# Expert phase: first-layer weights, first-layer bias and second-layer bias joined in one SBUF tensor, one Vector copy per block, and expert numbers read one block ahead

A Trainium2 kernel in raw Bass, reviewed for correctness before it was run.

## The reference

~~~python
import numpy as np
import jax
import jax.numpy as jnp
def _softmax(x, axis=-1):
    return jax.nn.softmax(x, axis=axis)
def _gelu(x):
    return jax.nn.gelu(x, approximate=True)
def _silu(x):
    return jax.nn.silu(x)
def _sigmoid(x):
    return jax.nn.sigmoid(x)
def _layernorm(x, axis=-1, eps=1e-05):
    m = jnp.mean(x, axis=axis, keepdims=True)
    v = jnp.var(x, axis=axis, keepdims=True)
    return (x - m) / jnp.sqrt(v + eps)
def _scatter_add(tgt, idx, src, axis=0):
    return tgt.at[idx].add(src)
def _segment_sum(src, seg, n):
    return jax.ops.segment_sum(src, seg, n)
kernel_name = 'mk_xattn_ffn_d2_seqx_r8_4cc5ed'
def setup_inputs(seed: int=0):
    np.random.seed(seed)
    _w = jnp.asarray
    def _rec_inputs():
        import jax
        import jax.numpy as jnp
        _rk = jax.random.key(seed)
        x = -0.0002928 + 1 * jax.random.normal(jax.random.fold_in(_rk, 1), (32, 128, 128), jnp.float32)
        _lenS = 128 - jax.random.randint(jax.random.fold_in(_rk, 7), (32,), 0, max(1, 128 // 4) + 1, jnp.int32)
        _lenS2 = 128 - jax.random.randint(jax.random.fold_in(_rk, 8), (32,), 0, max(1, 128 // 4) + 1, jnp.int32)
        _ctx_1024P = jax.random.normal(jax.random.fold_in(_rk, 11), (32, 16, 128), jnp.float32)
        _ctx_1024c = jax.random.dirichlet(jax.random.fold_in(_rk, 511), 0.3 * jnp.ones((16,), jnp.float32), (32, 128))
        _ctx_1024t = jnp.einsum('bsk,bkd->bsd', _ctx_1024c, _ctx_1024P)
        _ctx_1024t = _ctx_1024t * jax.lax.rsqrt(jnp.mean(jnp.square(_ctx_1024t)) + 1e-12) * 0.953939
        ctx_1024 = -1.39393e-06 + 0.999914 * (_ctx_1024t + 0.3 * jax.random.normal(jax.random.fold_in(_rk, 611), (32, 128, 128), jnp.float32))
        _validS = jnp.arange(128)[None, :] < _lenS[:, None]
        _validS2 = jnp.arange(128)[None, :] < _lenS2[:, None]
        _causal = jnp.tril(jnp.ones((128, 128), dtype=bool))
        mask_BxSxS2_ik1 = jnp.where(jnp.broadcast_to(_validS2[:, None, :], (32, 128, 128)), 1, 0).astype(jnp.int32)
        return (x, ctx_1024, mask_BxSxS2_ik1)
    x, ctx_1024, mask_BxSxS2_ik1 = _rec_inputs()
    def _L0_xattn_setup():
        import jax, jax.numpy as jnp
        import numpy as np
        import math
        D_MODEL = 128
        N_HEADS = 16
        D_K = D_MODEL // N_HEADS
        ROPE_BASE = 10000.0
        def rope_cos_sin(seq_len, d_k, base=ROPE_BASE, dtype=jnp.float32):
            inv_freq = 1.0 / base ** (jnp.arange(0, d_k, 2, dtype=dtype) / d_k)
            pos = jnp.arange(seq_len, dtype=dtype)
            freqs = jnp.outer(pos, inv_freq)
            return (jnp.cos(freqs), jnp.sin(freqs))
        def apply_rope(x, cos, sin):
            x1 = x[..., 0::2]
            x2 = x[..., 1::2]
            c = cos[None, None]
            s = sin[None, None]
            r1 = x1 * c - x2 * s
            r2 = x1 * s + x2 * c
            return jnp.stack([r1, r2], axis=-1).reshape(x.shape)
        key = jax.random.key(seed)
        ks = jax.random.split(key, 7)
        B, T = (2, 256)
        scale = 1.0 / math.sqrt(D_MODEL)
        return {'query': jax.random.normal(ks[0], (B, T, D_MODEL), jnp.float32), 'key': jax.random.normal(ks[1], (B, T, D_MODEL), jnp.float32), 'value': jax.random.normal(ks[2], (B, T, D_MODEL), jnp.float32), 'Wq': jax.random.normal(ks[3], (D_MODEL, D_MODEL), jnp.float32) * scale, 'Wk': jax.random.normal(ks[4], (D_MODEL, D_MODEL), jnp.float32) * scale, 'Wv': jax.random.normal(ks[5], (D_MODEL, D_MODEL), jnp.float32) * scale, 'Wo': jax.random.normal(ks[6], (D_MODEL, D_MODEL), jnp.float32) * scale}
    _L0_xattn_all = _L0_xattn_setup()
    _L0_xattn_in = {k: v for k, v in _L0_xattn_all.items() if k in ('Wq', 'Wk', 'Wv', 'Wo')}
    del _L0_xattn_all
    def _L0_ffn_setup():
        import jax, jax.numpy as jnp
        import numpy as np
        EPS = 1e-05
        def _quantize(W):
            gamma = jnp.mean(jnp.abs(W))
            return jnp.clip(jnp.round(W / (gamma + EPS)), -1.0, 1.0)
        key = jax.random.key(seed)
        k_x, k_w1, k_b1, k_w2, k_b2 = jax.random.split(key, 5)
        n_embd = 128
        d_ff = 4 * n_embd
        B, S = (4, 512)
        bound1 = 1.0 / np.sqrt(n_embd)
        bound2 = 1.0 / np.sqrt(d_ff)
        x = jax.random.normal(k_x, (B, S, n_embd), dtype=jnp.float32)
        W1 = jax.random.uniform(k_w1, (d_ff, n_embd), jnp.float32, -bound1, bound1)
        b1 = jax.random.uniform(k_b1, (d_ff,), jnp.float32, -bound1, bound1)
        W2 = jax.random.uniform(k_w2, (n_embd, d_ff), jnp.float32, -bound2, bound2)
        b2 = jax.random.uniform(k_b2, (n_embd,), jnp.float32, -bound2, bound2)
        return {'x': x, 'W1': W1, 'b1': b1, 'W2': W2, 'b2': b2}
    _L0_ffn_all = _L0_ffn_setup()
    _L0_ffn_in = {k: v for k, v in _L0_ffn_all.items() if k in ('W1', 'b1', 'W2', 'b2')}
    del _L0_ffn_all
    def _L1_xattn_setup():
        import jax, jax.numpy as jnp
        import numpy as np
        E = 128
        HQ = 16
        HK = 4
        D = E // HQ
        G = HQ // HK
        KVE = D * HK
        B = 2
        N = 256
        LN_EPS = 1e-05
        def _xavier(k, fan_out, fan_in):
            std = np.sqrt(2.0 / (fan_in + fan_out)).astype(np.float32)
            return jax.random.normal(k, (fan_out, fan_in), jnp.float32) * std
        key = jax.random.key(seed)
        ks = jax.random.split(key, 8)
        return {'query': jax.random.normal(ks[0], (B, N, E), jnp.float32), 'key': jax.random.normal(ks[1], (B, N, E), jnp.float32), 'value': jax.random.normal(ks[2], (B, N, E), jnp.float32), 'adj': jax.random.randint(ks[3], (B, N, N), 0, 2, jnp.int32), 'Wq': _xavier(ks[4], E, E), 'bq': jnp.zeros((E,), jnp.float32), 'Wk': _xavier(ks[5], KVE, E), 'bk': jnp.zeros((KVE,), jnp.float32), 'Wv': _xavier(ks[6], KVE, E), 'bv': jnp.zeros((KVE,), jnp.float32), 'Wo': _xavier(ks[7], E, E), 'bo': jnp.zeros((E,), jnp.float32), 'ln_g': jnp.ones((E,), jnp.float32), 'ln_b': jnp.zeros((E,), jnp.float32)}
    _L1_xattn_all = _L1_xattn_setup()
    _L1_xattn_in = {k: v for k, v in _L1_xattn_all.items() if k in ('Wq', 'bq', 'Wk', 'bk', 'Wv', 'bv', 'Wo', 'bo', 'ln_g', 'ln_b')}
    del _L1_xattn_all
    def _L1_ffn_setup():
        import jax, jax.numpy as jnp
        import numpy as np
        NUM_EXPERTS = 8
        IN_FEATURES = 128
        HIDDEN_FEATURES = 512
        GATE_DIM = 16
        EPS = 0.0001
        key = jax.random.key(seed)
        ks = jax.random.split(key, 7)
        hidden_states = jax.random.normal(ks[0], (1, 256, IN_FEATURES), dtype=jnp.float32)
        wg_red = jax.random.normal(ks[1], (GATE_DIM, IN_FEATURES), dtype=jnp.float32) * 0.02
        wg = jax.random.normal(ks[2], (NUM_EXPERTS, GATE_DIM), dtype=jnp.float32)
        w1 = jax.random.uniform(ks[3], (NUM_EXPERTS, IN_FEATURES, HIDDEN_FEATURES), dtype=jnp.float32)
        b1 = jax.random.uniform(ks[4], (NUM_EXPERTS, HIDDEN_FEATURES), dtype=jnp.float32)
        w2 = jax.random.uniform(ks[5], (NUM_EXPERTS, HIDDEN_FEATURES, IN_FEATURES), dtype=jnp.float32)
        b2 = jax.random.uniform(ks[6], (NUM_EXPERTS, IN_FEATURES), dtype=jnp.float32)
        return {'hidden_states': hidden_states, 'wg_red': wg_red, 'wg': wg, 'w1': w1, 'b1': b1, 'w2': w2, 'b2': b2}
    _L1_ffn_all = _L1_ffn_setup()
    _L1_ffn_in = {k: v for k, v in _L1_ffn_all.items() if k in ('wg_red', 'wg', 'w1', 'b1', 'w2', 'b2')}
    del _L1_ffn_all
    return {'x': x, 'ctx_1024': ctx_1024, 'mask_BxSxS2_ik1': mask_BxSxS2_ik1, 'L0_xattn_Wq': _L0_xattn_in['Wq'], 'L0_xattn_Wk': _L0_xattn_in['Wk'], 'L0_xattn_Wv': _L0_xattn_in['Wv'], 'L0_xattn_Wo': _L0_xattn_in['Wo'], 'L0_ffn_W1': _L0_ffn_in['W1'], 'L0_ffn_b1': _L0_ffn_in['b1'], 'L0_ffn_W2': _L0_ffn_in['W2'], 'L0_ffn_b2': _L0_ffn_in['b2'], 'L1_xattn_Wq': _L1_xattn_in['Wq'], 'L1_xattn_bq': _L1_xattn_in['bq'], 'L1_xattn_Wk': _L1_xattn_in['Wk'], 'L1_xattn_bk': _L1_xattn_in['bk'], 'L1_xattn_Wv': _L1_xattn_in['Wv'], 'L1_xattn_bv': _L1_xattn_in['bv'], 'L1_xattn_Wo': _L1_xattn_in['Wo'], 'L1_xattn_bo': _L1_xattn_in['bo'], 'L1_xattn_ln_g': _L1_xattn_in['ln_g'], 'L1_xattn_ln_b': _L1_xattn_in['ln_b'], 'L1_ffn_wg_red': _L1_ffn_in['wg_red'], 'L1_ffn_wg': _L1_ffn_in['wg'], 'L1_ffn_w1': _L1_ffn_in['w1'], 'L1_ffn_b1': _L1_ffn_in['b1'], 'L1_ffn_w2': _L1_ffn_in['w2'], 'L1_ffn_b2': _L1_ffn_in['b2']}
def reference(x, ctx_1024, mask_BxSxS2_ik1, L0_xattn_Wq, L0_xattn_Wk, L0_xattn_Wv, L0_xattn_Wo, L0_ffn_W1, L0_ffn_b1, L0_ffn_W2, L0_ffn_b2, L1_xattn_Wq, L1_xattn_bq, L1_xattn_Wk, L1_xattn_bk, L1_xattn_Wv, L1_xattn_bv, L1_xattn_Wo, L1_xattn_bo, L1_xattn_ln_g, L1_xattn_ln_b, L1_ffn_wg_red, L1_ffn_wg, L1_ffn_w1, L1_ffn_b1, L1_ffn_w2, L1_ffn_b2):
    import jax
    import jax.numpy as jnp
    def _L0_xattn_ref(query, key, value, Wq, Wk, Wv, Wo):
        import jax, jax.numpy as jnp
        import numpy as np
        import math
        D_MODEL = 128
        N_HEADS = 16
        D_K = D_MODEL // N_HEADS
        ROPE_BASE = 10000.0
        def rope_cos_sin(seq_len, d_k, base=ROPE_BASE, dtype=jnp.float32):
            inv_freq = 1.0 / base ** (jnp.arange(0, d_k, 2, dtype=dtype) / d_k)
            pos = jnp.arange(seq_len, dtype=dtype)
            freqs = jnp.outer(pos, inv_freq)
            return (jnp.cos(freqs), jnp.sin(freqs))
        def apply_rope(x, cos, sin):
            x1 = x[..., 0::2]
            x2 = x[..., 1::2]
            c = cos[None, None]
            s = sin[None, None]
            r1 = x1 * c - x2 * s
            r2 = x1 * s + x2 * c
            return jnp.stack([r1, r2], axis=-1).reshape(x.shape)
        B, Tq, _ = query.shape
        Tk = key.shape[1]
        Q = (query @ Wq.T).reshape(B, Tq, N_HEADS, D_K).transpose(0, 2, 1, 3)
        K = (key @ Wk.T).reshape(B, Tk, N_HEADS, D_K).transpose(0, 2, 1, 3)
        V = (value @ Wv.T).reshape(B, Tk, N_HEADS, D_K).transpose(0, 2, 1, 3)
        cos_q, sin_q = rope_cos_sin(Tq, D_K)
        cos_k, sin_k = rope_cos_sin(Tk, D_K)
        Q = apply_rope(Q, cos_q, sin_q)
        K = apply_rope(K, cos_k, sin_k)
        scores = jnp.einsum('bhqd,bhkd->bhqk', Q, K) / math.sqrt(D_K)
        attn = jax.nn.softmax(scores, axis=-1)
        out = jnp.einsum('bhqk,bhkd->bhqd', attn, V)
        out = out.transpose(0, 2, 1, 3).reshape(B, Tq, D_MODEL)
        return out @ Wo.T
    def _L0_ffn_ref(x, W1, b1, W2, b2):
        import jax, jax.numpy as jnp
        import numpy as np
        EPS = 1e-05
        def _quantize(W):
            gamma = jnp.mean(jnp.abs(W))
            return jnp.clip(jnp.round(W / (gamma + EPS)), -1.0, 1.0)
        Wq1 = _quantize(W1)
        Wq2 = _quantize(W2)
        h = jax.nn.relu(jnp.einsum('bsd,fd->bsf', x, Wq1) + b1)
        out = jnp.einsum('bsf,df->bsd', h, Wq2) + b2
        return out
    def _L1_xattn_ref(query, key, value, adj, Wq, bq, Wk, bk, Wv, bv, Wo, bo, ln_g, ln_b):
        import jax, jax.numpy as jnp
        import numpy as np
        E = 128
        HQ = 16
        HK = 4
        D = E // HQ
        G = HQ // HK
        KVE = D * HK
        B = 2
        N = 256
        LN_EPS = 1e-05
        def _xavier(k, fan_out, fan_in):
            std = np.sqrt(2.0 / (fan_in + fan_out)).astype(np.float32)
            return jax.random.normal(k, (fan_out, fan_in), jnp.float32) * std
        b, n, _ = query.shape
        q = query @ Wq.T + bq
        k = key @ Wk.T + bk
        v = value @ Wv.T + bv
        q = q.reshape(b, n, HQ, D).transpose(0, 2, 1, 3) / np.float32(np.sqrt(D))
        q = q.reshape(b, HK, G, n, D).transpose(0, 2, 1, 3, 4)
        k = k.reshape(b, n, HK, D).transpose(0, 2, 1, 3)
        v = v.reshape(b, n, HK, D).transpose(0, 2, 1, 3)
        sim = jnp.einsum('bghnd,bhsd->bghns', q, k)
        causal = jnp.tril(jnp.ones((n, n), bool))
        mask = causal[None, None, None, :, :] & (adj != 0)[:, None, None, :, :]
        neg = jnp.finfo(sim.dtype).min
        sim = jnp.where(mask, sim, neg)
        attn = jax.nn.softmax(sim, axis=-1)
        out = jnp.einsum('bghns,bhsd->bghnd', attn, v)
        out = out.transpose(0, 3, 2, 1, 4).reshape(b, n, E)
        mu = out.mean(-1, keepdims=True)
        var = jnp.mean(jnp.square(out - mu), -1, keepdims=True)
        out = (out - mu) / jnp.sqrt(var + LN_EPS) * ln_g + ln_b
        return out @ Wo.T + bo
    def _L1_ffn_ref(hidden_states, wg_red, wg, w1, b1, w2, b2):
        import jax, jax.numpy as jnp
        import numpy as np
        NUM_EXPERTS = 8
        IN_FEATURES = 128
        HIDDEN_FEATURES = 512
        GATE_DIM = 16
        EPS = 0.0001
        b, t, c = hidden_states.shape
        x = hidden_states.reshape(-1, c)
        xr = x @ wg_red.T
        wg_unit = wg / jnp.maximum(jnp.linalg.norm(wg, axis=1, keepdims=True), EPS)
        logits = xr @ wg_unit.T
        gates = jax.nn.softmax(logits, axis=1)
        indices_s = jnp.argmax(gates, axis=1)
        scores = jnp.max(gates, axis=1)
        E = wg.shape[0]
        out = jnp.zeros_like(x)
        for e in range(E):
            mask = (indices_s == e).astype(x.dtype)[:, None]
            h = jax.nn.gelu(x @ w1[e] + b1[e], approximate=False)
            out = out + mask * (h @ w2[e] + b2[e])
        out = out * scores[:, None]
        return out.reshape(b, t, c)
    x = x + _L0_xattn_ref(_layernorm(x, axis=-1), ctx_1024, ctx_1024, L0_xattn_Wq, L0_xattn_Wk, L0_xattn_Wv, L0_xattn_Wo)
    x = x + _L0_ffn_ref(_layernorm(x, axis=-1), L0_ffn_W1, L0_ffn_b1, L0_ffn_W2, L0_ffn_b2)
    x = x + _L1_xattn_ref(_layernorm(x, axis=-1), ctx_1024, ctx_1024, mask_BxSxS2_ik1, L1_xattn_Wq, L1_xattn_bq, L1_xattn_Wk, L1_xattn_bk, L1_xattn_Wv, L1_xattn_bv, L1_xattn_Wo, L1_xattn_bo, L1_xattn_ln_g, L1_xattn_ln_b)
    x = x + _L1_ffn_ref(_layernorm(x, axis=-1), L1_ffn_wg_red, L1_ffn_wg, L1_ffn_w1, L1_ffn_b1, L1_ffn_w2, L1_ffn_b2)
    return x
_drawn_inputs = setup_inputs
def setup_inputs(seed=0):
    import zlib
    import numpy as np
    out = dict(_drawn_inputs(seed))
    spreads = {'L1_xattn_bq': (0.0, 0.8),
     'L1_xattn_bk': (0.0, 0.8),
     'L1_xattn_bv': (0.0, 0.8),
     'L1_xattn_bo': (0.0, 0.8),
     'L1_xattn_ln_g': (1.0, 0.6),
     'L1_xattn_ln_b': (0.0, 0.8)}
    factors = {'L0_ffn_b1': 7.748,
     'L0_ffn_b2': 8.0,
     'L1_xattn_Wq': 8.0,
     'L1_xattn_Wk': 8.0,
     'L1_xattn_Wv': 5.888,
     'L1_xattn_Wo': 5.828,
     'L1_ffn_b1': 8.0,
     'L1_ffn_w2': 2.752,
     'L1_ffn_b2': 8.0}
    for name, (base, spread) in spreads.items():
        noise = np.random.default_rng([zlib.crc32(name.encode()), seed]).standard_normal(out[name].shape)
        drawn = base * np.exp(spread * noise) if base else spread * noise
        out[name] = jnp.asarray(drawn.astype(out[name].dtype))
    for name, factor in factors.items():
        out[name] = (out[name] * factor).astype(out[name].dtype)
    return out
~~~

## The kernel before

This version passed the check below.

Parts that the change does not touch are left out, as marked.

~~~python
from contextlib import ExitStack
from functools import partial
import numpy as np
import concourse.bass as bass
from concourse import mybir
ALU = mybir.AluOpType
ACT = mybir.ActivationFunctionType
AX = mybir.AxisListType
F32 = mybir.dt.float32
BF16 = mybir.dt.bfloat16
F16 = mybir.dt.float16
I32 = mybir.dt.int32
B, S, D = 32, 128, 128
HEADS, DK = 16, 8
KV1 = 4
FF = 512
FC = FF // 128
EXPERTS, GATE = 8, 16
QUARTERS = 4
HQ = HEADS // QUARTERS
PAIR = 2 * S
PAIRS = B // 2
BODY = 6
AHEAD = 8
START = -4
EARLY = 8
NB = (B - AHEAD) // BODY
QSLOT = (0, 0, 1, 0, 1, 2)
KSLOT = (0, 1, 0, 2, 1, 0)
SLOTS = len(QSLOT)
SLOT_ORDER = (0, 1, 2, 4, 3, 5)
ONES = float(np.uint32(0x3F803F80).view(np.float32))
STRIDE = 8
MAXROW = SLOTS
TILE = 64
VW = DK + 1
VCOL = 32
HALF = VCOL // 2
GROUPS = ((0, 2), (2, 8), (8, 16), (16, 20), (20, 24), (24, 28), (28, 32))
SCALE = float(1.0 / np.sqrt(np.float32(DK)))
MASKED = -float(2.0 ** 100)
LN_EPS = 1e-5
RW = 2 * D + 4
SCORE_AT, TOKEN_AT = 2 * D, 2 * D + 1
TOKENS = B * S
BLOCKS = B + EXPERTS - 1
DUMMIES = BLOCKS - B
REGION = TOKENS + 128
TURNS = 3
LAST = B + 6
BIG_ROUND = 12582912.0
def build(nc, a, out):
    ctx = ExitStack()
    with ctx:
        def sb(name, shape, dt=F32):
            return ctx.enter_context(nc.sbuf_tensor(name, shape, dt))
        sems = {}
        def sem(name):
            if name not in sems:
                sems[name] = ctx.enter_context(nc.semaphore(name))
# ... lines 61 to 63 left out
        SCORE = ctx.enter_context(nc.psum_tensor("score", [128, 2, 512], F32))
        SCORET = ctx.enter_context(nc.psum_tensor("scoreT", [128, 2, 512], F32))
        bank = [SCORE[:, 0, :], SCORE[:, 1, :], SCORET[:, 0, :], SCORET[:, 1, :]]
        bank += [ctx.enter_context(nc.psum_tensor(f"bank{i}", [128, 512], F32)) for i in range(4, 8)]
        PVOUT = bank[4]
        MAXT = bank[7][:, 264:328].bitcast(BF16)
        XNT, VAL = bank[5][:, 0:PAIR], bank[5][:, PAIR:2 * PAIR]
        HEADED = bank[5][:, 0:HEADS * HALF]
        QK = bank[6]
        OUTT, OUTP, OUTX = bank[7][:, 0:128], bank[7][:, 136:264], bank[7][:, 128:264]
        SUMS, FOLD = bank[7][:, 328:330], bank[7][:, 376:512]
        RANKS = bank[4][:, 256:256 + 2 * EXPERTS]
        BASE = bank[6][:, PAIR:PAIR + 2 * EXPERTS]
        XR = sb("XR", [128, B, RW])
        X = XR[:, :, D:2 * D]
        LX = XR[:, :, D - EXPERTS:2 * D]
        LOGITS = XR[:, :, D - EXPERTS:D]
        eye = sb("eye", [128, 128])
        eyeb = sb("eyeb", [128, 128], BF16)
        ones = sb("ones", [128, 128])
        warm = sb("warm", [128, 1])
        negI = sb("negI", [128, 128], BF16)
        upper = sb("upper", [128, 128], BF16)
        cosT = sb("cosT", [128, 128])
        sinT = sb("sinT", [128, 128])
        W0 = sb("W0", [128, 6, 128])
        W1Q = sb("W1Q", [128, 128])
        W1K = sb("W1K", [128, 128])
        W1V = sb("W1V", [128, 32])
        W1X = sb("W1X", [128, EXPERTS + 128])
        W1OT = sb("W1OT", [128, 128])
        W1G = sb("W1G", [128, EXPERTS + 128])
        lnb = sb("lnb", [128, 128])
        bob = sb("bob", [128, 128])
        bias1 = sb("bias1", [128, EXPERTS + 128])
        Wcp = sb("Wcp", [128, EXPERTS])
        Wc = sb("Wc", [128, EXPERTS])
        cols = sb("cols", [128, 8])
        rowsb = sb("rowsb", [128, 3, 128])
        F1 = sb("F1", [128, FF])
        F1b = sb("F1b", [128, FC])
        F2 = sb("F2", [128, FC, 128])
        M1b = sb("M1b", [128, EXPERTS, FC])
        WGR = sb("WGR", [GATE, 128])
        wgr = sb("wgr", [EXPERTS, GATE])
        M1 = sb("M1", [128, EXPERTS, FF])
        M2 = sb("M2", [128, EXPERTS, FC, 128])
        M2b = sb("M2b", [128, EXPERTS, 128])
        rank = sb("rank", [128, EXPERTS])
        ctxT = [sb(f"ctxT{i}", [128, PAIR]) for i in range(3)]
        adj = [sb(f"adj{i}", [128, 2, 128], I32) for i in range(3)]
        mask = sb("mask", [128, BODY, 128], BF16)
        swapped = sb("swapped", [128, BODY, 128], BF16)
        xst = sb("xst", [128, B, 6])
        xmv = sb("xmv", [128, B, 2])
        xrs = sb("xrs", [128, B])
        powers = sb("powers", [128, 9])
        xn = sb("xn", [128, 2, 128])
        xnT = sb("xnT", [128, PAIR])
        xsh = sb("xsh", [128, B])
        xsd = sb("xsd", [128, B])
        rotA = [sb(f"rotA{i}", [128, PAIR]) for i in range(2)]
        rotB = [sb(f"rotB{i}", [128, PAIR]) for i in range(2)]
        full = [sb(f"full{i}", [128, PAIR]) for i in range(2)]
        rest = [sb(f"rest{i}", [128, PAIR]) for i in range(2)]
        pieces = [sb(f"pieces{i}", [128, 2 * 3, PAIR], BF16) for i in range(3)]
        stack = [sb(f"stack{i}", [128, HEADS // 2, 2, PAIR], BF16) for i in range(3)]
        Qs = [s[:, :, 0, :] for s in stack]
        Ks = [s[:, :, 1, :] for s in stack]
        Vc = sb("Vc", [128, BODY, HEADS * VCOL])
        negmax = sb("negmax", [128, 2, 2, HEADS // 2])
        negrest = sb("negrest", [128, 2, HEADS // 2])
        negp = sb("negp", [128, 2, DK, HEADS // 2], BF16)
        negpT = [sb(f"negpT{i}", [128, 128], BF16) for i in range(2)]
        P32 = sb("P32", [128, QUARTERS, 512])
        outs = sb("outs", [128, 2, 128])
        rden = sb("rden", [128, HEADS])
        onorm = sb("onorm", [128, 128])
        ostat = sb("ostat", [128, 6])
        omv = sb("omv", [128, BODY, 2])
        orstd = sb("orstd", [128, BODY])
        oT = sb("oT", [128, 128])
        fxn = sb("fxn", [128, 2, 2, 128])
        fstats = sb("fstats", [128, 2, 2, 6])
        fmv = sb("fmv", [128, 2, 2, 2])
        frstd = sb("frstd", [128, 2, 2])
        fxnT = sb("fxnT", [128, 2, PAIR])
        hT = sb("hT", [128, 2, FC, PAIR])
        qred = sb("qred", [128, 2])
        qgam = sb("qgam", [128, 2])
        W1e = [sb(f"W1e{i}", [128, FF])[:] for i in range(TURNS)]
        bhT = [sb(f"bhT{i}", [128, FF])[:] for i in range(TURNS)]
        XA = [sb(f"XA{i}", [128, D])[:] for i in range(TURNS)]
        XB = [sb(f"XB{i}", [128, RW - D])[:] for i in range(TURNS)]
        bxT = [sb(f"bxT{i}", [128, 128])[:] for i in range(TURNS)]
        by = [sb(f"by{i}", [128, D + 1])[:] for i in range(TURNS)]
        b1e = [sb(f"b1e{i}", [128, FC])[:] for i in range(TURNS)]
        wgT = sb("wgT", [GATE, EXPERTS])
        wgn = sb("wgn", [EXPERTS, 3])
        wgs = sb("wgs", [EXPERTS, 2, GATE])
        mstats = sb("mstats", [128, B, 6])
        mmv = sb("mmv", [128, B, 2])
        mrstd = sb("mrstd", [128, B])
        mshift = sb("mshift", [128, B])
        spent = P32[:].rearrange("p c n -> p (c n)")
        past = spent[0:1, 0:2 * BLOCKS * EXPERTS].rearrange("p (i n e) -> p i n e", i=2, e=EXPERTS)
        lg = sb("lg", [128, TURNS, 2, EXPERTS])
        ex = sb("ex", [128, TURNS, 2, EXPERTS])
        cand = sb("cand", [128, 2, EXPERTS])
        product = sb("product", [128, 2, EXPERTS])
        chosen = sb("chosen", [128, TURNS, 2, EXPERTS], F16)
        both = sb("both", [128, EXPERTS], F16)
        sums = sb("sums", [128, TURNS, EXPERTS], F16)
        regions = sb("regions", [128, EXPERTS])
        top = sb("top", [128, 3, B])
        sloti = sb("sloti", [128, B], I32)
        first = sb("first", [128, 3, EXPERTS + 1])
        blank = sb("blank", [128, EXPERTS, RW])
        zero = blank[:, 0, 0:2 * D]
        nothing = blank[:, 0, 0:PAIR // 2].bitcast(BF16)
        blk = sb("blk", [1, BLOCKS])
        steps = sb("steps", [1, EXPERTS])
        place = sb("place", [1, 3, BLOCKS])
        base = sb("base", [1, BLOCKS], I32)
        ends = sb("ends", [1, EXPERTS], I32)
        expert = sb("expert", [1, BLOCKS], I32)
        before = sb("before", [128, 128], F16)
        onesh = sb("onesh", [128, 128], F16)
        rows_d = nc.dram_tensor("expert_rows", [(EXPERTS + 1) * REGION, RW], F32, kind="Internal").ap()
        xd = a["x"].rearrange("b s d -> s b d")
        maskd = a["mask"].rearrange("b q k -> q b k")
        ctxd = a["ctxT"]
        first_loads = [
            (eye[:], a["eye"]), (W0[:], a["W0"].rearrange("n e m -> e n m")), (cosT[:], a["cosT"]), (sinT[:], a["sinT"]),
            (eyeb[:], a["eyeb"]),
        ]
        other_loads = [
            (wgr[:], a["wg"]), (negI[:], a["negI"]), (upper[:], a["upper"]),
            (W1Q[:], a["W1Q"]), (W1K[:], a["W1K"]), (W1V[:], a["W1V"]),
            (W1X[:, EXPERTS:], a["W1O"]), (W1OT[:], a["W1OT"]), (cols[:, 0:5], a["cols"]),
            (rowsb[:, 0, 0:32], a["bv"].partition_broadcast(128)),
            (rowsb[:, 1, :], a["bo"].partition_broadcast(128)),
            (rowsb[:, 2, :], a["b2"].partition_broadcast(128)),
            (F1b[:], a["F1b"]), (WGR[:], a["WGR"]), (rank[:], a["rank"].partition_broadcast(128)),
            (before[:], a["before"]), (blk[:], a["blk"].rearrange("(o n) -> o n", o=1)),
        ]
        late_loads = [(F1[:], a["F1"]), (F2[:], a["F2"].rearrange("(c p) n -> p c n", p=128))]
        expert_loads = [
            (M1b[:], a["M1b"]),
            (M2b[:].rearrange("p e n -> p (e n)"), a["M2b"].rearrange("e n -> (e n)").partition_broadcast(128)),
            (M1[:], a["M1"].rearrange("e p n -> p e n")),
            (M2[:], a["M2"].rearrange("e (c p) n -> p e c n", p=128)),
        ]
        X_CHUNKS = 4
        FIRST_LOADED, LOADED, EXPERTS_LOADED = 16 * len(first_loads), 16 * (len(other_loads) + len(late_loads)), 16 * len(expert_loads)
        def rows_of(tile, s):
            return tile[s:s + 15 * STRIDE + 1:STRIDE]
        def both_pieces(b, s):
            q, k = QSLOT[s], 3 + KSLOT[s]
            return pieces[b][:, q:k + 1:k - q, :]
        body = {}
        def run(step, t):
            body["i"] = t // BODY
            step(t, t % BODY)
        def run_early(step, p):
            if isinstance(p, int) and p >= PAIRS - EARLY:
                run(step, p - (PAIRS - EARLY) - AHEAD)
        def body_loop(eng, step, first=-AHEAD, before=None, end=B + 3):
            for t in range(first, BODY):
                if before and t in before:
                    before[t]()
                run(step, t)
            with eng.Fori(1, NB) as i:
                body["i"] = i
                for j in range(BODY):
                    step(i * BODY + j, j)
            for t in range(NB * BODY, end):
                if before and t in before:
# ... lines 242 to 259 left out
        def is_batch(t):
            return not isinstance(t, int) or 0 <= t < B
        def is_pair(p):
            return not isinstance(p, int) or 0 <= p < PAIRS
        def pair(k):
            return body["i"] * (BODY // 2) + k // 2
        def turn(k):
            return k // 2 % 3
        def turns(k):
            return body["i"] + k // BODY + 1
        def block_loop(eng, step, first, end):
            body["entered"] = False
            for j in range(first, 2 * TURNS):
                step(j, j % TURNS, j // TURNS + 1)
            body["entered"] = True
            with eng.Fori(1, BLOCKS // TURNS // 2) as i:
                for r in range(2 * TURNS):
                    step(i * (2 * TURNS) + r, r % TURNS, i * 2 + (r // TURNS + 1))
            body["entered"] = True
            for j in range(BLOCKS - TURNS, end):
                step(j, j % TURNS, j // TURNS + 1)
        block = ctx.enter_context(nc.Block())
        @block.sync
        def _(sp):
# ... lines 284 to 289 left out
            def attention(L):
                T0, P0 = L * B, L * PAIRS
                n_kv = (HEADS, KV1)[L]
                def known(value):
                    return value if isinstance(value, int) else sp.snap(value)
                def load_ctx(k):
                    p, b = pair(k), turn(k)
                    if is_pair(p):
                        read, column = known(p + P0 - 2), known(p * PAIR)
                        sp.wait_ge(sem("v_projected"), count(read))
                        sp.dma_start(ctxT[b][:], ctxd[:, bass.ds(column, PAIR)]).then_inc(sem(f"ctx_loaded{L}{b}"), 16)
                def load_adj(k):
                    p, b = pair(k), turn(k)
                    if is_pair(p):
                        made, row = known(p - 2), known(p * 2)
                        sp.wait_ge(sem("mask_made"), count(made))
                        sp.dma_start(adj[b][:], maskd[:, bass.ds(row, 2), :]).then_inc(sem(f"adj_loaded{b}"), 16)
                def stack_free(p):
                    read = 4 * P0 if L and isinstance(p, int) and p < 3 else known(4 * (p + P0 - 2))
                    sp.wait_ge(sem("scoresT_ready"), count(read))
                def blank_max(k):
# ... lines 311 to 314 left out
                def stack_both(k):
                    p, b = pair(k), turn(k)
                    if is_pair(p):
                        high, middle, low = known(p + P0 + 1), known(3 * (p + P0) + 1), known(3 * (p + P0) + 3)
                        sp.wait_ge(sem("q_high"), high)
                        sp.wait_ge(sem("k_high"), high)
# ... lines 321 to 328 left out
                def swap_mask(k):
                    p, b = pair(k), turn(k)
                    if is_pair(p):
                        slots = slice(k % BODY, k % BODY + 2)
                        sp.wait_ge(sem("mask_made"), known(p + 1))
                        for lo, hi in ((0, TILE), (TILE, 0)):
                            sp.dma_start(swapped[lo:lo + TILE, slots, :], mask[hi:hi + TILE, slots, :]
# ... lines 336 to 377 left out
            for e in range(EXPERTS // 2):
                row = sp.value_load(ends[0:1, e:e + 1], min_val=0, max_val=(EXPERTS + 1) * REGION - 128)
                sp.dma_start(rows_d[bass.ds(row, 128), :], blank[:, e, :]).then_inc(sem("rows_blank"), 16)
            def first_row(j):
                return sp.value_load(base[0:1, bass.ds(j, 1)], min_val=0, max_val=(EXPERTS + 1) * REGION - 128)
            def load_xn(j, r, row):
                sp.wait_ge(sem("b_transposed"), count(j - TURNS + 1))
                sp.dma_start(XA[r], rows_d[bass.ds(row, 128), 0:D]).then_inc(sem(f"xa_loaded{r}"), 16)
            def load_x(j, r, row):
                sp.wait_ge(sem("b_y_ready"), count(j - TURNS + 1))
                sp.dma_start(XB[r], rows_d[bass.ds(row, 128), D:RW]).then_inc(sem(f"xb_loaded{r}"), 16)
            sp.wait_ge(sem("expert_ready"), 1)
            rows = {r: first_row(r) for r in range(TURNS)}
# ... lines 391 to 405 left out
        def _(pe):
# ... lines 407 to 411 left out
            def attention(L):
# ... lines 413 to 415 left out
                NORM = (2, 4)[L]
                WQ, WK, WV, WO = ((W0[:, 0, :], W0[:, 2, :], W0[:, 4, :], W0[:, 5, :]) if L == 0 else
# ... lines 418 to 596 left out
                def ranks(k):
                    u, b = pair(k), turn(k)
                    if is_pair(u):
# ... lines 600 to 605 left out
                        nc.tensor.matmul(RANKS.rearrange("p (t e) -> p t e", e=EXPERTS), onesh[:],
                                         sums[:, b:b + 1, :].broadcast_to([128, 2, EXPERTS]),
                                         start=False, stop=True, skip_group_check=True).then_inc(sem("ranked"), 1)
                def project(j, half):
                    if j % 2 == 0:
# ... lines 611 to 635 left out
            def ffn(early):
# ... lines 637 to 643 left out
                def up(p, b):
                    if is_pair(p):
                        pe.wait_ge(sem("f_xnT_ready"), p + 1)
                        for c in range(FC):
                            if c % 2 == 0:
                                pe.wait_ge(sem("f_relu"), count(FC * (p - 1) + c + 2))
                            mm = nc.tensor.matmul(bank[2 + c // 2][:, c % 2 * PAIR:(c % 2 + 1) * PAIR], F1[:, c * 128:(c + 1) * 128],
                                                  fxnT[:, b, :], start=True, stop=True)
                            if c % 2 == 1:
                                mm.then_inc(sem("f_up"), 1)
                def down(p, b):
                    pe.wait_ge(sem("f_relu"), FC * (p + 1))
                    for h in range(2):
                        pe.wait_ge(sem("f_added"), count(2 * p + h - 1))
# ... lines 658 to 684 left out
            def experts():
                def step(j, r, turn):
                    n1, n2 = (r + 1) % TURNS, (r + 2) % TURNS
                    if not isinstance(j, int) or j + 2 < BLOCKS:
                        pe.wait_ge(sem(f"xa_loaded{n2}"), 16 * (turn + (r + 2) // TURNS))
                        pe.wait_ge(sem("b_xT_ready"), count(j + 2))
                        nc.tensor.transpose(bank[0][:, 0:128], XA[n2], eye[:]).then_inc(sem("b_transposed"), 1)
                    if not isinstance(j, int) or 0 <= j + 1 < BLOCKS:
                        if isinstance(j, int) and j + 2 >= BLOCKS:
                            pe.wait_ge(sem("b_xT_ready"), j + 2)
                        pe.wait_ge(sem("b_picked"), count(j + 2))
                        for c in range(FC):
                            mm = nc.tensor.matmul(bank[1 + n1][:, c * 128:(c + 1) * 128], W1e[n1][:, c * 128:(c + 1) * 128], bxT[n1],
# ... lines 698 to 743 left out
        def _(act):
# ... lines 745 to 880 left out
            def experts():
                def step(j, r, turn):
                    n1, n2 = (r + 1) % TURNS, (r + 2) % TURNS
                    if not isinstance(j, int) or j + 2 < BLOCKS:
                        act.wait_ge(sem("b_transposed"), count(j + 3))
                        nc.scalar.copy(bxT[n2], bank[0][:, 0:128]).then_inc(sem("b_xT_ready"), 1)
                    if not isinstance(j, int) or 0 <= j + 1 < BLOCKS:
                        act.wait_ge(sem("b_up"), count(j + 2))
# ... lines 889 to 907 left out
            for e in range(EXPERTS // 2, EXPERTS):
                row = act.value_load(ends[0:1, e:e + 1], min_val=0, max_val=(EXPERTS + 1) * REGION - 128)
                nc.scalar.dma_start(rows_d[bass.ds(row, 128), :], blank[:, e, :]).then_inc(sem("rows_blank"), 16)
            experts()
        @block.gpsimd
        def _(pool):
# ... lines 914 to 928 left out
            def x_shift(name, tiles, n, index):
# ... lines 930 to 934 left out
                pool.wait_ge(sem(name + "_rstd"), 3 * index + 2)
                nc.gpsimd.tensor_tensor(xsh[:, tiles], xmv[:, tiles, 0], xrs[:, tiles], ALU.mult).then_inc(sem(name + "_rstd"), 1)
                pool.wait_ge(sem(name + "_rstd"), 3 * index + 3)
                nc.gpsimd.tensor_tensor(xsh[:, tiles], zero[:, 0:n], xsh[:, tiles], ALU.subtract).then_inc(sem(name), 2)
            def x_deviation(tiles, index):
                pool.wait_ge(sem("shifted1_rstd"), 3 * index + 2)
                nc.gpsimd.tensor_tensor(xsd[:, tiles], xsd[:, tiles], xrs[:, tiles], ALU.mult).then_inc(sem("x_deviated"), 2)
            def x_group(g):
                lo, end = GROUPS[g]
# ... lines 944 to 1079 left out
            for r in range(TURNS):
                pool.wait_ge(sem(f"gone_out{r}"), 16 * (BLOCKS // TURNS))
        @block.vector
        def _(dve):
            nc.vector.memset(ones[:], 1.0).then_inc(sem("ones_set"), 1)
            nc.vector.memset(XR[:, :, SCORE_AT:RW], 0.0).then_inc(sem("tails_cleared"), 1)
            nc.vector.memset(onesh[:], 1.0).then_inc(sem("ones_set"), 1)
            nc.vector.memset(first[:], 0.0).then_inc(sem("ones_set"), 1)
# ... lines 1088 to 1106 left out
            def attention(L):
                T0, P0 = L * B, L * PAIRS
                n_kv = (HEADS, KV1)[L]
                NORM = (2, 4)[L]
# ... lines 1111 to 1172 left out
                def norm_out(t):
                    if is_batch(t):
                        dve.wait_ge(sem("out_transposed"), count(t + T0))
                        dve.wait_ge(sem(f"out_norm{L}"), NORM * t + 1)
                        nc.vector.tensor_tensor(onorm[:].rearrange("p (h d) -> p h d", d=DK), headed[:, :, 0:DK],
                                                rden[:].unsqueeze(2).broadcast_to([128, HEADS, DK]), ALU.mult).then_inc(sem(f"out_norm{L}"), 1)
                def out_stats(t, k):
                    if is_batch(t):
# ... lines 1181 to 1199 left out
                def base_values(k):
                    p = pair(k)
                    if is_pair(p):
# ... lines 1203 to 1206 left out
                        nc.vector.tensor_tensor(LOGITS[:, tiles, :], BASE.rearrange("p (t e) -> p t e", e=EXPERTS),
                                                xsd[:, tiles].unsqueeze(2).broadcast_to([128, 2, EXPERTS]), ALU.mult).then_inc(sem("base_read"), 1)
                def tile_stats(t):
                    if is_batch(t):
# ... lines 1211 to 1214 left out
                def choose(u):
# ... lines 1216 to 1226 left out
                    dve.wait_ge(sem("logits_centred"), u + 1)
                    nc.vector.scalar_tensor_tensor(cand[:], lg[:, r], 0.0, ranked, ALU.is_ge, ALU.mult).then_inc(sem("topped"), 1)
                    dve.wait_ge(sem("topped"), 3 * u + 2)
                    nc.vector.tensor_reduce(top[:, 1, tiles], cand[:], AX.X, ALU.max).then_inc(sem("topped"), 1)
# ... lines 1231 to 1247 left out
                def place_of(u):
                    if is_pair(u):
                        dve.wait_ge(sem("ranked"), u + 1)
                        nc.vector.tensor_tensor(product[:], RANKS.rearrange("p (t e) -> p t e", e=EXPERTS), chosen[:, u % TURNS],
                                                ALU.mult).then_inc(sem("ranks_read"), 1)
                        dve.wait_ge(sem("ranks_read"), u + 1)
                        with nc.allow_low_precision("row numbers are exact"):
                            nc.vector.tensor_reduce(sloti[:, 2 * u:2 * u + 2], product[:], AX.X, ALU.add).then_inc(sem("slots_ready"), 1)
                def score(u):
                    if is_pair(u):
# ... lines 1258 to 1260 left out
                        dve.wait_ge(sem("gate_summed"), u + 1)
                        nc.vector.reciprocal(XR[:, tiles, SCORE_AT], top[:, 2, tiles]).then_inc(sem("scored"), 1)
                def step(t, j):
                    if L and j % 2 == 1:
# ... lines 1265 to 1299 left out
            def ffn(early):
                def x_of(p):
                    if isinstance(p, int):
                        return lambda i: X[:, 2 * p + i, :]
                    return lambda i: X[:, bass.ds(p * 2 + i, 1), :].rearrange("p o d -> p (o d)")
                def stats_of(p, b):
                    if is_pair(p):
# ... lines 1307 to 1343 left out
            def table():
                c = bank[6][:, 0:EXPERTS]
                n = first[:, 1, 0:EXPERTS]
                nc.vector.tensor_scalar(n, c, 63.5, 1.0 / 128, ALU.add, ALU.mult).then_inc(sem("placing"), 1)
                dve.wait_ge(sem("placing"), 1)
                nc.vector.tensor_scalar(n, n, BIG_ROUND, None, ALU.add).then_inc(sem("placing"), 1)
                dve.wait_ge(sem("placing"), 2)
                nc.vector.scalar_tensor_tensor(n, n, BIG_ROUND, regions[:], ALU.subtract, ALU.subtract).then_inc(sem("placing"), 1)
                dve.wait_ge(sem("placing"), 3)
                nc.vector.tensor_tensor_scan(first[:, 0, 1:EXPERTS + 1], n, zero[:, 0:EXPERTS], 0.0, ALU.add, ALU.add).then_inc(sem("placing"), 1)
                dve.wait_ge(sem("placing"), 4)
                over = [1, BLOCKS, EXPERTS]
                nc.vector.tensor_tensor(past[:, 0], blk[:].unsqueeze(2).broadcast_to(over),
                                        first[0:1, 0, 1:EXPERTS + 1].unsqueeze(1).broadcast_to(over), ALU.is_ge).then_inc(sem("placing"), 1)
                nc.vector.scalar_tensor_tensor(first[0:1, 2, 0:EXPERTS], rank[0:1, :], float(REGION), zero[0:1, 0:EXPERTS],
                                               ALU.mult, ALU.add).then_inc(sem("placing"), 1)
                dve.wait_ge(sem("placing"), 6)
                nc.vector.scalar_tensor_tensor(first[0:1, 2, 0:EXPERTS], first[0:1, 0, 0:EXPERTS], -128.0, first[0:1, 2, 0:EXPERTS],
                                               ALU.mult, ALU.add).then_inc(sem("placing"), 1)
                nc.vector.tensor_reduce(place[:, 0, :], past[:, 0], AX.X, ALU.add).then_inc(sem("placing"), 1)
                dve.wait_ge(sem("placing"), 8)
                nc.vector.tensor_scalar(expert[:], place[:, 0, :], float(EXPERTS - 1), None, ALU.min).then_inc(sem("placing"), 1)
                nc.vector.tensor_tensor(steps[:], first[0:1, 2, 1:EXPERTS + 1], first[0:1, 2, 0:EXPERTS], ALU.subtract).then_inc(sem("placing"), 1)
                dve.wait_ge(sem("placing"), 10)
                nc.vector.tensor_tensor(past[:, 1], past[:, 0], steps[:].unsqueeze(1).broadcast_to(over), ALU.mult).then_inc(sem("placing"), 1)
                dve.wait_ge(sem("placing"), 11)
                nc.vector.tensor_reduce(place[:, 1, :], past[:, 1], AX.X, ALU.add).then_inc(sem("placing"), 1)
                dve.wait_ge(sem("placing"), 12)
                nc.vector.scalar_tensor_tensor(place[:, 2, :], blk[:], 128.0, place[:, 1, :], ALU.mult, ALU.add).then_inc(sem("placing"), 1)
                dve.wait_ge(sem("placing"), 13)
                nc.vector.tensor_scalar(base[:], place[:, 2, :], float(EXPERTS * REGION), None, ALU.add).then_inc(sem("expert_ready"), 1)
            def experts():
                def step(j, r, turn):
                    n2 = (r + 2) % TURNS
                    if not isinstance(j, int) or 0 <= j + 2 < BLOCKS:
                        e = dve.value_load(expert[0:1, bass.ds(j + 2, 1)], min_val=0, max_val=EXPERTS - 1)
                        nc.vector.tensor_copy(b1e[n2], M1b[:, bass.ds(e, 1), :].rearrange("p o c -> p (o c)")).then_inc(sem("b_bias"), 1)
                        nc.vector.tensor_copy(W1e[n2], M1[:, bass.ds(e, 1), :].rearrange("p o n -> p (o n)")).then_inc(sem("b_picked"), 1)
                    if not isinstance(j, int) or 0 <= j < BLOCKS:
                        dve.wait_ge(sem(f"xb_loaded{r}"), 16 * turn)
                        dve.wait_ge(sem(f"gone_out{r}"), count(16 * (turn - 1)))
                        nc.vector.tensor_copy(by[r].bitcast(I32)[:, D:D + 1], XB[r].bitcast(I32)[:, TOKEN_AT - D:TOKEN_AT - D + 1]
                                              ).then_inc(sem("b_numbered"), 1)
                        e = dve.value_load(expert[0:1, bass.ds(j, 1)], min_val=0, max_val=EXPERTS - 1)
                        nc.vector.scalar_tensor_tensor(XB[r][:, 0:D], M2b[:, bass.ds(e, 1), :].rearrange("p o n -> p (o n)"),
                                                       XB[r][:, SCORE_AT - D:SCORE_AT - D + 1], XB[r][:, 0:D], ALU.mult, ALU.add
                                                       ).then_inc(sem("b_biased"), 1)
                        dve.wait_ge(sem("b_biased"), count(j + 1))
                        dve.wait_ge(sem("b_down"), count(j + 1))
                        nc.vector.scalar_tensor_tensor(by[r][:, 0:D], bank[4 + r][:, 0:D], XB[r][:, SCORE_AT - D:SCORE_AT - D + 1],
                                                       XB[r][:, 0:D], ALU.mult, ALU.add).then_inc(sem("b_y_ready"), 1)
                dve.wait_ge(sem("expert_ready"), 1)
                dve.wait_ge(sem("experts_loaded"), EXPERTS_LOADED)
                block_loop(dve, step, -2, BLOCKS)
            def x_group(g):
                lo, end = GROUPS[g]
                dve.wait_ge(sem(f"x_loaded{lo // (B // X_CHUNKS)}"), 16)
                for t in range(lo, end):
                    nc.vector.bn_stats(xst[:, t, :], X[:, t, :]).then_inc(sem("x0_stats"), 1)
                dve.wait_ge(sem("x0_stats"), lo + end)
                for t in range(lo, end):
                    nc.vector.bn_aggr(xmv[:, t, :], xst[:, t, :]).then_inc(sem("x0_stats"), 1)
            step = attention(0)
            def clear(i):
                nc.vector.memset(stack[i][:].bitcast(F32)[:, :, 1, :], ONES).then_inc(sem("stacks_cleared"), 1)
            x_group(0)
            x_group(1)
            for i in range(3):
                clear(i)
            dve.wait_ge(sem("first_loaded"), FIRST_LOADED)
            for t in range(-AHEAD, START):
                run(step, t)
            dve.wait_ge(sem("zeros_set"), 1)
            FW = (F1[:], F2[:].rearrange("p c n -> p (c n)"))
            def sum_weights():
                dve.wait_ge(sem("weights_loaded"), LOADED)
                for i, w in enumerate(FW):
                    nc.vector.tensor_reduce(qred[:, i:i + 1], w, AX.X, ALU.add, apply_absolute_value=True).then_inc(sem("abs_summed"), 1)
            def mean_abs():
                dve.wait_ge(sem("abs_total"), 1)
                nc.vector.tensor_scalar(qgam[:], SUMS, 1.0 / (FF * D), 1e-5, ALU.mult, ALU.add).then_inc(sem("mean_abs"), 1)
                dve.wait_ge(sem("mean_abs"), 1)
                nc.vector.reciprocal(qred[:], qgam[:]).then_inc(sem("mean_abs"), 1)
            def quantize(i):
                w = FW[i]
                dve.wait_ge(sem("mean_abs"), 2)
                nc.vector.tensor_scalar(w, w, qred[:, i:i + 1], 1.0, ALU.mult, ALU.min).then_inc(sem(f"quant{i}"), 1)
                dve.wait_ge(sem(f"quant{i}"), 1)
                nc.vector.tensor_scalar(w, w, -1.0, BIG_ROUND, ALU.max, ALU.add).then_inc(sem(f"quant{i}"), 1)
                dve.wait_ge(sem(f"quant{i}"), 2)
                nc.vector.tensor_scalar(w, w, BIG_ROUND, None, ALU.subtract).then_inc(sem("quantized"), 1)
            def gate_square():
                sum_weights()
                nc.vector.tensor_tensor(wgs[:, 0, :], wgr[:], wgr[:], ALU.mult).then_inc(sem("gate_unit"), 1)
                dve.wait_ge(sem("gate_unit"), 1)
                nc.vector.tensor_reduce(wgn[:, 0:1], wgs[:, 0, :], AX.X, ALU.add).then_inc(sem("gate_unit"), 1)
            def gate_unit():
# ... lines 1441 to 1445 left out
                dve.wait_ge(sem("gate_unit"), 4)
                nc.vector.tensor_scalar(wgs[:, 1, :], wgr[:], wgn[:, 0:1], None, ALU.mult).then_inc(sem("gate_unit"), 1)
                quantize(0)
            def gate_turned():
# ... lines 1450 to 1452 left out
            def gate_plain():
                dve.wait_ge(sem("gate_joined"), 1)
                nc.vector.tensor_copy(Wcp[:], FOLD[:, 0:EXPERTS]).then_inc(sem("gate_plain"), 1)
                nc.vector.tensor_scalar(lnb[:], ones[:], cols[:, 3:4], None, ALU.mult).then_inc(sem("ln_scaled"), 1)
                nc.vector.tensor_scalar(bob[:], ones[:], cols[:, 4:5], None, ALU.mult).then_inc(sem("ln_scaled"), 1)
            def gate_centred():
                dve.wait_ge(sem("gate_plain"), 1)
                dve.wait_ge(sem("gate_total"), 1)
                nc.vector.scalar_tensor_tensor(Wc[:], FOLD[:, 0:EXPERTS], -1.0 / D, Wcp[:], ALU.mult, ALU.add).then_inc(sem("gate_centred"), 1)
            def scale_norm():
                dve.wait_ge(sem("gate_output"), 1)
                nc.vector.tensor_copy(W1X[:, 0:EXPERTS], FOLD[:, 0:EXPERTS]).then_inc(sem("ln_scaled"), 1)
                dve.wait_ge(sem("ln_scaled"), 3)
                nc.vector.tensor_scalar(W1G[:], W1X[:], cols[:, 2:3], None, ALU.mult).then_inc(sem("ln_scaled"), 1)
                begin(0)
            def fold_bias():
# ... lines 1469 to 1472 left out
            def fold_norm():
                dve.wait_ge(sem("ln_summed"), 2)
                nc.vector.scalar_tensor_tensor(W1X[:], FOLD, -1.0 / D, W1G[:], ALU.mult, ALU.add).then_inc(sem("ln_folded"), 1)
                begin(2)
            def regions_set():
                begin(3)
                nc.vector.tensor_scalar(regions[:], rank[:], float(REGION // 128), None, ALU.mult).then_inc(sem("regions_set"), 1)
                nc.vector.tensor_scalar(sums[:, 0, :], rank[:], float(REGION // 128), None, ALU.mult).then_inc(sem("regions_set"), 1)
            early = attention(1)
            begin, every = ffn(early)
# ... lines 1483 to 1511 left out
def kernel(**inputs):
# ... lines 1513 to 1555 left out
    for name, v in arrays.items():
        v = np.ascontiguousarray(v)
        feeds[f"in_{name}"] = v
        aps[name] = nc.dram_tensor(f"in_{name}", v.shape, mybir.dt.from_np(v.dtype), kind="ExternalInput").ap()
    out = nc.dram_tensor("out_0", (TOKENS + (DUMMIES + EXPERTS) * 128, D), F32, kind="ExternalOutput").ap()
# ... lines 1561 to 1564 left out
~~~

## The change

The three per-expert arrays that the Vector engine picks from become one tensor, `ME`, of 512 + 4 + 128 columns per expert. A single `tensor_copy` then brings weights, bias and output bias of a block into a rotating buffer `We`, where two copies and a dynamically addressed operand stood before. The expert number for the next copy is loaded into a register during the previous block, ahead of the wait for that block's down projection, so the load's latency is hidden. The number is read again on entering and on leaving the hardware loop, so that no register value crosses a loop boundary.

~~~diff
--- before.py
+++ after.py
@@ -102,14 +102,12 @@
         rowsb = sb("rowsb", [128, 3, 128])
         F1 = sb("F1", [128, FF])
         F1b = sb("F1b", [128, FC])
         F2 = sb("F2", [128, FC, 128])
-        M1b = sb("M1b", [128, EXPERTS, FC])
         WGR = sb("WGR", [GATE, 128])
         wgr = sb("wgr", [EXPERTS, GATE])
-        M1 = sb("M1", [128, EXPERTS, FF])
+        ME = sb("ME", [128, EXPERTS, FF + FC + D])
         M2 = sb("M2", [128, EXPERTS, FC, 128])
-        M2b = sb("M2b", [128, EXPERTS, 128])
         rank = sb("rank", [128, EXPERTS])
         ctxT = [sb(f"ctxT{i}", [128, PAIR]) for i in range(3)]
         adj = [sb(f"adj{i}", [128, 2, 128], I32) for i in range(3)]
         mask = sb("mask", [128, BODY, 128], BF16)
@@ -150,15 +148,15 @@
         fxnT = sb("fxnT", [128, 2, PAIR])
         hT = sb("hT", [128, 2, FC, PAIR])
         qred = sb("qred", [128, 2])
         qgam = sb("qgam", [128, 2])
-        W1e = [sb(f"W1e{i}", [128, FF])[:] for i in range(TURNS)]
+        We = [sb(f"We{i}", [128, FF + FC + D])[:] for i in range(TURNS)]
+        W1e, b1e, b2e = [w[:, 0:FF] for w in We], [w[:, FF:FF + FC] for w in We], [w[:, FF + FC:] for w in We]
         bhT = [sb(f"bhT{i}", [128, FF])[:] for i in range(TURNS)]
         XA = [sb(f"XA{i}", [128, D])[:] for i in range(TURNS)]
         XB = [sb(f"XB{i}", [128, RW - D])[:] for i in range(TURNS)]
         bxT = [sb(f"bxT{i}", [128, 128])[:] for i in range(TURNS)]
         by = [sb(f"by{i}", [128, D + 1])[:] for i in range(TURNS)]
-        b1e = [sb(f"b1e{i}", [128, FC])[:] for i in range(TURNS)]
         wgT = sb("wgT", [GATE, EXPERTS])
         wgn = sb("wgn", [EXPERTS, 3])
         wgs = sb("wgs", [EXPERTS, 2, GATE])
         mstats = sb("mstats", [128, B, 6])
@@ -208,11 +206,11 @@
             (before[:], a["before"]), (blk[:], a["blk"].rearrange("(o n) -> o n", o=1)),
         ]
         late_loads = [(F1[:], a["F1"]), (F2[:], a["F2"].rearrange("(c p) n -> p c n", p=128))]
         expert_loads = [
-            (M1b[:], a["M1b"]),
-            (M2b[:].rearrange("p e n -> p (e n)"), a["M2b"].rearrange("e n -> (e n)").partition_broadcast(128)),
-            (M1[:], a["M1"].rearrange("e p n -> p e n")),
+            (ME[:, :, FF:FF + FC], a["M1b"]),
+            (ME[:, :, FF + FC:], a["M2b"].partition_broadcast(128)),
+            (ME[:, :, 0:FF], a["M1"].rearrange("e p n -> p e n")),
             (M2[:], a["M2"].rearrange("e (c p) n -> p e c n", p=128)),
         ]
         X_CHUNKS = 4
         FIRST_LOADED, LOADED, EXPERTS_LOADED = 16 * len(first_loads), 16 * (len(other_loads) + len(late_loads)), 16 * len(expert_loads)
@@ -1372,29 +1370,36 @@
                 nc.vector.scalar_tensor_tensor(place[:, 2, :], blk[:], 128.0, place[:, 1, :], ALU.mult, ALU.add).then_inc(sem("placing"), 1)
                 dve.wait_ge(sem("placing"), 13)
                 nc.vector.tensor_scalar(base[:], place[:, 2, :], float(EXPERTS * REGION), None, ALU.add).then_inc(sem("expert_ready"), 1)
             def experts():
+                known = {}
+                def read_expert(j):
+                    if not isinstance(j, int) or j < BLOCKS:
+                        known["e"] = dve.value_load(expert[0:1, bass.ds(j, 1)], min_val=0, max_val=EXPERTS - 1)
                 def step(j, r, turn):
                     n2 = (r + 2) % TURNS
+                    if body["entered"]:
+                        read_expert(j + 2)
+                        body["entered"] = False
                     if not isinstance(j, int) or 0 <= j + 2 < BLOCKS:
-                        e = dve.value_load(expert[0:1, bass.ds(j + 2, 1)], min_val=0, max_val=EXPERTS - 1)
-                        nc.vector.tensor_copy(b1e[n2], M1b[:, bass.ds(e, 1), :].rearrange("p o c -> p (o c)")).then_inc(sem("b_bias"), 1)
-                        nc.vector.tensor_copy(W1e[n2], M1[:, bass.ds(e, 1), :].rearrange("p o n -> p (o n)")).then_inc(sem("b_picked"), 1)
+                        nc.vector.tensor_copy(We[n2], ME[:, bass.ds(known["e"], 1), :].rearrange("p o n -> p (o n)")).then_inc(sem("b_picked"), 1)
                     if not isinstance(j, int) or 0 <= j < BLOCKS:
                         dve.wait_ge(sem(f"xb_loaded{r}"), 16 * turn)
                         dve.wait_ge(sem(f"gone_out{r}"), count(16 * (turn - 1)))
                         nc.vector.tensor_copy(by[r].bitcast(I32)[:, D:D + 1], XB[r].bitcast(I32)[:, TOKEN_AT - D:TOKEN_AT - D + 1]
                                               ).then_inc(sem("b_numbered"), 1)
-                        e = dve.value_load(expert[0:1, bass.ds(j, 1)], min_val=0, max_val=EXPERTS - 1)
-                        nc.vector.scalar_tensor_tensor(XB[r][:, 0:D], M2b[:, bass.ds(e, 1), :].rearrange("p o n -> p (o n)"),
-                                                       XB[r][:, SCORE_AT - D:SCORE_AT - D + 1], XB[r][:, 0:D], ALU.mult, ALU.add
-                                                       ).then_inc(sem("b_biased"), 1)
+                        dve.wait_ge(sem("b_picked"), count(j + 1))
+                        nc.vector.scalar_tensor_tensor(XB[r][:, 0:D], b2e[r], XB[r][:, SCORE_AT - D:SCORE_AT - D + 1],
+                                                       XB[r][:, 0:D], ALU.mult, ALU.add).then_inc(sem("b_biased"), 1)
+                    read_expert(j + 3)
+                    if not isinstance(j, int) or 0 <= j < BLOCKS:
                         dve.wait_ge(sem("b_biased"), count(j + 1))
                         dve.wait_ge(sem("b_down"), count(j + 1))
                         nc.vector.scalar_tensor_tensor(by[r][:, 0:D], bank[4 + r][:, 0:D], XB[r][:, SCORE_AT - D:SCORE_AT - D + 1],
                                                        XB[r][:, 0:D], ALU.mult, ALU.add).then_inc(sem("b_y_ready"), 1)
                 dve.wait_ge(sem("expert_ready"), 1)
                 dve.wait_ge(sem("experts_loaded"), EXPERTS_LOADED)
+                read_expert(0)
                 block_loop(dve, step, -2, BLOCKS)
             def x_group(g):
                 lo, end = GROUPS[g]
                 dve.wait_ge(sem(f"x_loaded{lo // (B // X_CHUNKS)}"), 16)
~~~

## The check

The check is the build for the chip, then a run in the instruction-level simulator with its race detector on. The run must end, and the outputs must be finite and agree with the reference within bounds. The ways it can end:

A. it passes
B. a data race: two accesses to the same memory (SBUF, PSUM or DRAM) that nothing orders, a PSUM bank conflict among them
C. a semaphore race: a wait that different increments can meet, or an increment or clear that is not ordered with a wait and can change what the wait sees
D. deadlock or hang: instructions wait on each other for ever, whether the build finds the cycle, the simulator stops, or the run times out
E. NaN or inf turns up in an output or on the way
F. wrong values: finite, but they differ from the reference by more than the check allows
G. a read of memory that was never written or still holds another tile's data, or an access out of bounds
H. the build refuses the kernel: no space, an operand or instruction that the hardware rules do not allow, or a check of the builder such as low-precision accumulation
I. the chip stops the program with an error

## The review, before the run

**Expert numbers, trip by trip.** `BLOCKS` is 39. `read_expert(0)` runs before the loop.
- The prologue covers j = -2..5. Step -2 copies block 0 into slot (1+2)%3 = 0 and then reads number 1. Step -1 copies block 1 into slot 1, and so on to step 5, which copies block 7.
- `Fori(1, 6)` covers j = 6..35. `entered` is true at the first unrolled step, so `read_expert(j + 2)` reloads. Each later step uses the previous step's `read_expert(j + 3)`. The largest index is 35 + 3 = 38, the last element of `expert`.
- The epilogue covers 36..38. Step 36 reloads number 38 and copies block 38 into slot 2. `read_expert(39)` is skipped by `j < BLOCKS`, and steps 37 and 38 copy nothing.
- No register value is used across a loop edge. Tracing is sequential per engine, and `block_loop` resets `entered`, so other engines cannot disturb it.

**`We[n2]` reuse.** Step j overwrites the slot of block j-1, which has three readers.
- PE (`W1e`) and ACT (`b1e`) are done once block j-1's down product exists. DVE waited for that in step j-1 with `dve.wait_ge(sem("b_down"), count(j + 1))`.
- The new DVE reader (`b2e[r]`) is closed by the `b_biased` wait in the same step.
- The first three copies go to fresh slots.

**Read after write.**
- `b_picked` rises by one per block, so block j's copy brings it to j+1. The new DVE wait is `count(j + 1)`, and that copy was issued two steps earlier, so it cannot block.
- PE's `count(j + 2)` for block j+1 is unchanged.
- ACT reads `b1e` after `b_up`, which follows PE's `b_picked` wait. The bias is now written by the very instruction that increments `b_picked`, so the chain is direct.

**Removed increment.** `b_bias` is no longer raised. A surviving wait in ACT's omitted lines would hang at the first block. ACT needs no such wait, since the visible `act.wait_ge(sem("b_up"), count(j + 2))` already covers the bias. ACT is untouched by the diff, so this rests on inference.

**Loads.** There are still four transfers, so `EXPERTS_LOADED` = 64 holds, and DVE waits for it before the first copy. The three column ranges of `ME` (0:512, 512:516, 516:644) are disjoint. The kernel already lets different writers fill interleaved strided parts of one tensor, as in `stack`. `a["M2b"].partition_broadcast(128)` is now applied to a two-dimensional array, giving [128, 8, 128], which matches the destination. The visible uses elsewhere are flat, so the builder's acceptance is not shown. `M1b` arrives in 16-byte runs, 1024 of them, far below the descriptor limit in the Trainium skill's "DMA: Bandwidth & Descriptors".

**Space.** `ME` equals the three old tensors: 8 × 644 × 4 = 20,608 bytes per partition. `We` adds 3 × 128 × 4 = 1,536 bytes. Summing all visible tensors gives about 208,770 bytes before and 210,310 after, plus under 2 KB of padding. The Trainium skill's "SBUF — State Buffer" gives about 208 KiB usable, 212,992 bytes. It fits, narrowly.

**Shapes and numerics.** The source [128, 1, 644] rearranges to [128, 644], equal to `We`. `b2e` is [128, 128], matching `XB[r][:, 0:D]`. All data is fp32 and the arithmetic is unchanged. All operands start at partition 0.

**`expert` read.** `read_expert(0)` follows `dve.wait_ge(sem("expert_ready"), 1)`, and nothing visible rewrites `expert` afterwards.

**Least trust:** the dropped `b_bias` increment against the omitted ACT lines. The two-dimensional broadcast and the SBUF margin come next.

A 0.86, B 0.02, C 0.01, D 0.045, E 0.005, F 0.015, G 0.01, H 0.03, I 0.005

Forecast: A.

## The result

The version passed the check. It also gave the right result on a Trainium2 chip.

## An earlier try

An earlier version of this change failed with a data race:

~~~text
RaceCondition: Single-core race (core 0)
READ(We0) without proper synchronization with prior op WRITE(We0) which is DVE instruction #1082, but this READ is only synchronized with DVE instructions through #1081.
Prior Instruction I-12125 : DVE TensorCopy out=[dt.float32@We0_set:[[644, 128], [1, 644]]] in=[dt.float32@ME_set:R[DVE_tmp_12130][[5152, 128], [1, 644]]]  update:S[b_picked]++1
Current Instruction I-12169 : DVE TensorScalarPtr out=[dt.float32@XB0_set:[[132, 128], [1, 128]]] in=[dt.float32@We0_set+516:[[644, 128], [1, 128]], dt.float32@XB0_set+128:[[132, 128], [1, 1]], dt.float32@XB0_set:[[132, 128], [1, 128]]] op0=AluOpType.mult reverse0=False op1=AluOpType.add reverse1=False apply_transpose=False is_tensor_scalar_addr=False is_scalar_tensor_tensor=True is_tensor_tensor_scan=False negate_second_output=False  update:S[b_biased]++1
~~~

From that version to this one:

~~~diff
--- before.py
+++ after.py
@@ -1375,25 +1375,25 @@
                 def read_expert(j):
                     if not isinstance(j, int) or j < BLOCKS:
                         known["e"] = dve.value_load(expert[0:1, bass.ds(j, 1)], min_val=0, max_val=EXPERTS - 1)
                 def step(j, r, turn):
                     n2 = (r + 2) % TURNS
                     if body["entered"]:
                         read_expert(j + 2)
                         body["entered"] = False
                     if not isinstance(j, int) or 0 <= j + 2 < BLOCKS:
-                        dve.wait_ge(sem("b_y_ready"), count(j))
                         nc.vector.tensor_copy(We[n2], ME[:, bass.ds(known["e"], 1), :].rearrange("p o n -> p (o n)")).then_inc(sem("b_picked"), 1)
                     if not isinstance(j, int) or 0 <= j < BLOCKS:
                         dve.wait_ge(sem(f"xb_loaded{r}"), 16 * turn)
                         dve.wait_ge(sem(f"gone_out{r}"), count(16 * (turn - 1)))
                         nc.vector.tensor_copy(by[r].bitcast(I32)[:, D:D + 1], XB[r].bitcast(I32)[:, TOKEN_AT - D:TOKEN_AT - D + 1]
                                               ).then_inc(sem("b_numbered"), 1)
+                        dve.wait_ge(sem("b_picked"), count(j + 1))
                         nc.vector.scalar_tensor_tensor(XB[r][:, 0:D], b2e[r], XB[r][:, SCORE_AT - D:SCORE_AT - D + 1],
                                                        XB[r][:, 0:D], ALU.mult, ALU.add).then_inc(sem("b_biased"), 1)
                     read_expert(j + 3)
                     if not isinstance(j, int) or 0 <= j < BLOCKS:
                         dve.wait_ge(sem("b_biased"), count(j + 1))
                         dve.wait_ge(sem("b_down"), count(j + 1))
                         nc.vector.scalar_tensor_tensor(by[r][:, 0:D], bank[4 + r][:, 0:D], XB[r][:, SCORE_AT - D:SCORE_AT - D + 1],
                                                        XB[r][:, 0:D], ALU.mult, ALU.add).then_inc(sem("b_y_ready"), 1)
                 dve.wait_ge(sem("expert_ready"), 1)
~~~

## Why

**Copy to read of `We`, block 0: the riskiest place.** DVE writes `We[0]` at step -2 and reads `b2e[0]` at step 0. Between the two it issues the copies of blocks 1 and 2 and the `b_numbered` copy.

In the shown version `dve.wait_ge(sem("b_picked"), count(j + 1))` stands before the read. At j = 0 it asks for 1, which the first copy supplies. The earlier try lacked this line and failed on the pair: "READ(We0) without proper synchronization with prior op WRITE(We0) which is DVE instruction #1082, but this READ is only synchronized with DVE instructions through #1081."

The count places that failure at block 0.
- For block j ≥ 1, step j-1 waits on `b_biased` for its own add. That add is issued after step j-2's copy, so the wait already covers it.
- Steps -2 and -1 issue no `b_biased` add and no such wait, so block 0 has nothing.
- "Through #1081" fits the table's last instruction, which DVE awaited through `expert_ready`.

The new wait therefore does needed work once and repeats known order afterwards. This takes a wait on one DVE instruction to cover the earlier ones, as the wording "through" suggests.

The earlier try's `dve.wait_ge(sem("b_y_ready"), count(j))` could not help. At steps -2, -1 and 0 no output exists, so `count` must yield nothing to wait for.

**Overwriting `We[n2]`.** Step j overwrites block j-1's slot, since (j+2) % 3 equals (j-1) % 3. Two waits of step j-1 close this.
- `dve.wait_ge(sem("b_biased"), count(j + 1))` covers the DVE reader of `b2e`.
- `dve.wait_ge(sem("b_down"), count(j + 1))` covers PE and ACT, whose reads of `W1e` and `b1e` come before block j-1's down product. Part of that chain is in omitted lines.

The passing run had no `b_y_ready` wait before the copy. That wait was unnecessary: the two waits above already cover the readers named there, and the instruction that raises `b_y_ready` reads the PSUM bank and `XB`, not `We`. Dropping the `b_biased` wait would leave no visible semaphore order between the `b2e` read and the next copy into that slot (not run).

**Expert numbers.** Prologue steps -2..5 copy blocks 0..7, the loop's steps 6..35 copy blocks 8..37, and step 36 copies block 38. Inside a region, step j uses the number read by step j-1's `read_expert(j + 3)`.

At the loop's first unrolled step, `if body["entered"]` reloads the number. Without it, the body would refer to the value read at step 5, number 8. That is the right block's number on the first trip and the wrong block's on later ones (not run). `j < BLOCKS` keeps index 39 of a 39-element tensor from being read.

**`b_bias`.** Its increment is gone and the run ended, so no wait was left needing it. ACT's bias is now written by the instruction that raises `b_picked`. PE waits for that before the product that raises `b_up`, and ACT waits on `b_up`.

**Loads and space.** There are still four transfers, so the wait for 64 holds. The build accepted the two-dimensional `partition_broadcast` and the larger tensors.

**Not settled.** No run leaves out only the `b_picked` wait: the earlier try also had the `b_y_ready` wait. No run shows the effect of dropping the reload or the `b_biased` wait. The speed of the change is not shown.

## On a chip

This version also gave the right result on a Trainium2 chip, but that alone would not prove the order of the `We` copy and its read. The Trainium skill's page "VectorE: DVE Perf Modes" measures stale same-engine reads without a semaphore and says one intervening Vector instruction removed them; three lie between block 0's copy and its read, so the earlier try might also have come out right there (not run).

## The review in hindsight

The forecast was right. The deciding step was the paragraph on read after write: "`b_picked` rises by one per block, so block j's copy brings it to j+1." With the reuse argument by `b_biased` and `b_down`, it closes both directions of `We`. The trace of expert numbers through prologue, loop and epilogue holds as well.

One thing the review left out is why the new wait is needed. The review checks that it "cannot block", but not what would be unordered without it. Asking that shows that blocks 1 onward are already covered by the previous step's `b_biased` wait, and that block 0 has no other cover. That is the pair on which the earlier try failed.

"Least trust" went instead to the dropped `b_bias` increment. That was a fair doubt about lines not printed, and the run closed it.

## What to carry to other kernels

When an operand moves from a constant table into a rotating buffer filled by the same engine, give the read its own wait on the copy's semaphore; program order on the Vector engine did not satisfy the race detector. Check the first block separately: a wait that later blocks inherit from the step before may not exist in the prologue. For reuse of the buffer, count only waits that cover its actual readers; here a wait on the final output could be dropped because the previous step's waits on `b_biased` and `b_down` already covered the readers.
